# A change to a kernel

A Trainium2 kernel in raw Bass. Each change is traced through the code before it is run; then its result is given, and at the end why.

## The inputs

The reference program's inputs, by name, type and shape:

~~~text
x: float32 [8, 64, 256, 4]
x_txt: int32 [8, 77]
L0_tok_Wq_w: float32 [64, 64]
L0_tok_Wq_b: float32 [64]
L0_tok_Wk_w: float32 [64, 64]
L0_tok_Wk_b: float32 [64]
L0_tok_Wv_w: float32 [64, 64]
L0_tok_Wv_b: float32 [64]
L0_tok_w_bias: float32 [256, 256]
L0_tok_out_w: float32 [256, 256]
L0_tok_out_b: float32 [256]
L0_tok_ln_g: float32 [256]
L0_tok_ln_b: float32 [256]
L0_tok_local_mask: bool [256, 256]
L0_txt_emb_table: float32 [50257, 64]
L0_txt_conv_w: float32 [3, 64, 64]
L0_txt_conv_b: float32 [64]
L0_txt_spos0: float32 [64, 64]
L0_txt_spos1: float32 [64, 64]
L0_attn_q_proj_weight: float32 [256, 256]
L0_attn_k_proj_weight: float32 [256, 256]
L0_attn_v_proj_weight: float32 [256, 256]
L0_attn_o_proj_weight: float32 [256, 256]
L0_ffn_w_gate: int32 [768, 256]
L0_ffn_w_up: int32 [768, 256]
L0_ffn_w_down: int32 [256, 768]
~~~

## The kernel

This version passes the check below. Parts that the changes do not touch are left out, as marked.

~~~python
from contextlib import ExitStack
import numpy as np
import concourse.bass as bass
from concourse import mybir
B, F, L, H4, D = 8, 64, 256, 4, 64
MODEL = H4 * F
T = 77
S = L + T
HEADS, HD = 16, 16
HIDDEN = 768
P = 128
TILES = [(0, P), (P, P), (2 * P, T)]
KEND = [P, 2 * P, S]
QW = [S, S - P, T]
QOFF = [0, S, 2 * S - P]
PW = sum(QW)
CH = MODEL // P
HC = HIDDEN // P
SB = -(-S // 32)
EPS = 1e-5
STK_PARTS = 6
RUNS_Q = [(0, 3), (0, 2), (0, 1)]
RUNS_K = [(0, 3), (1, 2), (2, 1)]
STK = HD * STK_PARTS
MASKED = -1e30
LAST = B - 1
PAIRS = B // 2 - 1
REST_AFTER = [5, 6, 8, 9]
QK_AFTER = [3, 5, 6, 8]
DOWN_AFTER = [8, 9, 10]
PE_ORDER = "s0 s1 g0 u0 s2 w0 g1 u1 s3 g2 s4 u2 w1 g3 s5 u3 s6 g4 w2 u4 s7 g5 u5 w3".split()
ACT_ORDER = "e0 e1 t0 e2 h0 t1 e3 h1 t2 e4 h2 t3 e5 h3 e6 t4 h4 e7 t5 h5".split()
DVE_ORDER = "a0 h0 n0 h1 h2 n1 h3 h4 n2 h5 n3".split()
POOL_ORDER = "s0 s1 a0 s2 h0 s3 h1 s4 h2 s5 h3 s6 p0 h4 s7 h5 p1".split()
HSCALE = 2.0 ** -4
ARENA = 13706
MIX_AVG, MIX_NORM = 5, 7
LN_STEPS = 8
HH = HEADS // 2
SM = [unit for h in (0, HH)
      for unit in [(0, h, HH, 4), (1, h, 4, 2), (1, h + 4, 4, 2)] + [(2, h + 2 * i, 2, 1) for i in range(4)]]
SMH = len(SM) // 2
def build(nc, x_mix, x_flat, tokens, pos, wkv, wq, bq, bk, bv, wbt, maskt, outw, rows3,
          emb, convw, spos, wqkv_t, wo_t, rmask, wgu, wd, out):
    f32, bf16, f16 = mybir.dt.float32, mybir.dt.bfloat16, mybir.dt.float16
    i32, u8 = mybir.dt.int32, mybir.dt.uint8
    ALU, ACT, AX = mybir.AluOpType, mybir.ActivationFunctionType, mybir.AxisListType
    ctx = ExitStack()
    with ctx:
        def sb(name, shape, dt=f32):
            return ctx.enter_context(nc.sbuf_tensor(name, shape, dt))
        def sem(name):
            return ctx.enter_context(nc.semaphore(name))
        resid = sb("resid", [P, B, 3, MODEL])
        ident = sb("ident", [P, P])
        identb = sb("identb", [P, P], bf16)
        causal = sb("causal", [P, P], bf16)
        tok_sb = sb("tok_sb", [T, B], i32)
        nhalf = sb("nhalf", [P, 3])
        one = sb("one", [P, 1])
        arena = sb("arena", [P, ARENA])
        def carver():
            at = [0]
            def take(*dims, dt=f32, rows=P):
                words = int(np.prod(dims)) // (1 if dt == f32 else 2)
                part = arena[0:rows, at[0]:at[0] + words]
                at[0] += words
                assert at[0] <= ARENA
                part = part if dt == f32 else part.bitcast(dt)
                names = "abcd"[:len(dims)]
                return part.rearrange(f"p ({' '.join(names)}) -> p {' '.join(names)}", **dict(zip(names, dims)))
            return take
        early, late = carver(), carver()
        pos_sb = early(F, rows=T)
# ... lines 75 to 115 left out
        nm_a = sb("nm_a", [P, 3])
        rs_a = sb("rs_a", [P, 3])
        nb_a = sb("nb_a", [P, 3])
        xln = sb("xln", [P, 3, MODEL])
        xlnT = sb("xlnT", [P, CH, S])
        parts = sb("parts", [P, 3, 4, S], bf16)
# ... lines 122 to 124 left out
        QS, KS = ([x[:, :].rearrange("p (h t) -> p h t", h=HEADS) for x in xs2] for xs2 in (qstack, kstack))
        V = [sb(f"V{p}", [P, 3, HEADS, 32])[:, :, :, :] for p in range(2)]
# ... lines 127 to 134 left out
        OT = sb("OT", [P, 2, S])
# ... lines 136 to 139 left out
        nm_f = sb("nm_f", [P, 3])
        rs_f = sb("rs_f", [P, 3])
        nb_f = sb("nb_f", [P, 3])
        xlnf = late(3, MODEL)
        xfh = late(CH, S, dt=f16)
        xfl = late(CH, S, dt=f16)
# ... lines 146 to 157 left out
        bank = [ctx.enter_context(nc.psum_tensor(f"bank{i}", [P, 1024], f32)) for i in range(4)]
        half = [bank[0], bank[1]]
        PB = [bank[2][:, 0:512], bank[2][:, 512:1024]]
        TAIL = [(PB[0], PB[1]), (bank[0][:, 0:512], bank[0][:, 512:1024])]
        OB, MB = bank[3][:, 0:512], bank[3][:, 512:1024]
        TAIL_DOWN = [x[:, 0:MODEL] for x in (MB, OB, bank[1])]
        qk_dram = [nc.dram_tensor(f"qk_parts{p}", [2, CH, 3, P, S], bf16).ap() for p in range(2)]
        m_dram = [nc.dram_tensor(f"max_rows{p}", [2 * HH, S], bf16).ap() for p in range(2)]
# ... lines 166 to 176 left out
        def since(n, k):
            return not isinstance(n, int) or n >= k
        def before(n, k):
            return not isinstance(n, int) or n < k
        def prep_banks(n):
            return PB if since(n, 1) else [PB[1], MB]
        @block.sync
        def _(sp):
            def load(dst, src, name):
                sp.dma_start(dst, src).then_inc(s[name], 16)
            def load_x(n):
                load(xs[:, :, :], x_mix[bass.ds(n, 1)].rearrange("a p h l -> (a p) h l"), "x_loaded")
# ... lines 189 to 198 left out
            def next_batch(n):
                sp.wait_ge(s["q_mm"], n)
                load_x(n)
# ... lines 202 to 207 left out
            def store_parts(n, par):
                for part in range(3):
                    sp.wait_ge(s[f"part{part + 1}"], 4 * n + 4)
                    for qk, slot in enumerate((part, 2 - part)):
                        sp.dma_start(qk_dram[par][qk, :, slot].rearrange("c p t -> p c t"),
                                     parts[:, part, 2 * qk:2 * qk + 2, :]).then_inc(s["parts_stored"], 16)
# ... lines 214 to 225 left out
            def max_rows(n, par, hf):
                sp.wait_ge(s["mt_copied"], 2 * n + hf + 1)
                sp.dma_start(m_dram[hf], mT[hf][:, :]).then_inc(s["m_stored"], 16)
                sp.wait_ge(s["m_stored"], 16 * (2 * n + hf + 1))
                sp.dma_start(QS[par][STK:STK + 2, HH * hf:HH * hf + HH, :],
                             m_dram[hf].rearrange("(r h) t -> r h t", r=2)).then_inc(s[f"m_loaded{hf}"], 16)
            def store_out(n):
                sp.wait_ge(s["final_ready"], 3 * n + 3)
                sp.sem_inc(s["held_sync"], 1)
                for dst, src in ((out[bass.ds(n, 1), 0:L, :].rearrange("a (t p) m -> p (a t) m", p=P),
                                  ost[:, 0:2, :]),
                                 (out[bass.ds(n, 1), L:S, :].rearrange("a p m -> (a p) m"), ost[0:T, 2, :])):
                    sp.dma_start(dst, src).then_inc(s["out_stored"], 16)
            def step(n, par):
                max_rows(n, par, 0)
                if before(n, LAST):
                    store_parts(n + 1, 1 - par)
                if since(n, 2):
                    store_out(n - 2)
                max_rows(n, par, 1)
                if before(n, LAST):
                    load_stacks(n + 1, 1 - par, since(n, 1))
# ... lines 248 to 263 left out
        def _(pool):
            g = nc.gpsimd
            pool.dma_start(tok_sb[:, :], tokens).then_inc(s["loaded_tok"], 16)
            def load_xf(n):
                pool.dma_start(xf[:, :, :], x_flat[bass.ds(n, 1)].rearrange("a p t m -> (a p) t m")) \
                    .then_inc(s["xf_loaded"], 16)
# ... lines 270 to 298 left out
            def residual_in(n):
                pool.wait_ge(s["xf_loaded"], 16 * (n + 1))
                if since(n, 1):
                    pool.wait_ge(s["mix_norm"], MIX_NORM * (n - 1) + 1)
                g.tensor_tensor(xfb[:, :, :], xf[:, :, :], bias_row, ALU.add).then_inc(s["xfb_ready"], 1)
                if before(n, LAST):
                    pool.wait_ge(s["xfb_ready"], n + 1)
                    pool.sem_inc(s["held_pool"], 1)
                    load_xf(n + 1)
            def inverse_root(n, counted, count, dst, src, done):
                pool.wait_ge(s[counted], count)
                g.tensor_tensor(dst[:, :], src[:, :], nhalf[:, 0:src.shape[1]], ALU.pow).then_inc(s[done], 1)
            def norm_scales(n, ln, nm, ve, rs, nb, rstd, steps=LN_STEPS):
                inverse_root(n, ln, steps * (n + 1), rs, ve, rstd)
                pool.wait_ge(s[rstd], 2 * n + 1)
                g.tensor_tensor(nb[:, :], nm[:, :], rs[:, :], ALU.mult).then_inc(s[rstd], 1)
            def mix_scales(n):
                norm_scales(n, "mix_norm", nm_m, ve_m, rs_m, nb_m, "mix_rstd", MIX_NORM)
            def gain(n):
                pool.wait_ge(s["hn_ready"], 2 * (n + 1))
                g.tensor_tensor(hg[:, :, :], hn[:, :, :], gain_row, ALU.mult).then_inc(s["hg_ready"], 1)
                pool.wait_ge(s["hg_ready"], n + 1)
                g.tensor_tensor(resid[:, bass.ds(n, 1), 0:2, :].rearrange("p a t m -> p (a t) m"), hg[:, :, :],
                                shift_row, ALU.add).then_inc(s["resid_ready"], 1)
            def att_inverse_root(n):
                norm_scales(n, "att_ln", nm_a, ve_a, rs_a, nb_a, "att_rstd")
            def third_part(n, c):
                pool.wait_ge(s["part2"], 4 * n + c + 1)
                g.tensor_tensor(parts[:, 2, c, :], rest[:, c, :], parts[:, 1, c, :], ALU.subtract) \
                    .then_inc(s["part3"], 1)
            def keep_past(n, k):
                for kt, (_, rows) in enumerate(TILES):
                    pool.wait_ge(s["exp_done"], 24 * n + 3 * k + kt + 1)
                    pool.sem_inc(s["held_pool"], 1)
                    blk = probs[0:rows, k % 4, :, QOFF[kt]:QOFF[kt] + rows]
                    g.affine_select(out=blk, in_=blk, compare_op=ALU.is_ge, fill=0.0, base=0,
                                    pattern=[[0, 2], [1, rows]], channel_multiplier=-1) \
                        .then_inc(s["selected"], 1)
            def pack(n, c):
                pool.wait_ge(s["normed"], 4 * n + 2 * c + 2)
                if since(n, 1) and c == 0:
                    pool.wait_ge(s["oproj_mm"], 3 * n)
                g.tensor_tensor(OT[:, c, :], oh[:, 2 * c, :], oh[:, 2 * c + 1, :], ALU.add) \
                    .then_inc(s["packed"], 1)
            def low_half(n, c):
                pool.wait_ge(s["h_hi"], HC * n + c + 1)
                g.tensor_tensor(hTl[:, c, :], hh[:, c % 2, :], hTh[:, c, :], ALU.subtract) \
                    .then_inc(s["h_lo"], 1)
            def ffn_inverse_root(n):
                norm_scales(n, "ffn_ln", nm_f, ve_f, rs_f, nb_f, "ffn_rstd")
            residual_in(0)
            residual_in(1)
            mix_scales(0)
            def mix_step(n):
                gain(n - 2)
                residual_in(n)
                mix_scales(n - 1)
# ... lines 356 to 367 left out
            def step(n):
                if since(n, 1):
                    ffn_inverse_root(n - 1)
                if before(n, LAST):
                    pool.wait_ge(s["parts_stored"], 96 * (n + 1))
                    for c in range(4):
                        third_part(n + 1, c)
                for item in POOL_ORDER:
                    kind, k = item[0], int(item[1])
                    if kind == "s":
                        keep_past(n, k)
                    elif kind == "a":
                        if before(n, LAST - 1):
                            att_inverse_root(n + 2)
                    elif kind == "p":
                        pack(n, k)
                    elif since(n, 1):
                        low_half(n - 1, k)
            step(0)
# ... lines 387 to 395 left out
        def _(act):
# ... lines 397 to 411 left out
            def key_exps(n):
                for t in range(2):
                    act.wait_ge(s["kv_mm"], 2 * n + t + 1)
                    if since(n, 1) and t == 0:
                        act.wait_ge(s["nd_mm"], 2 * n)
                    kv = half[0][:, 512 * t:512 * t + 512].rearrange("p (h w) -> p h w", h=2)
                    a.activation(ekv[:, t, 1, :].rearrange("p (h w) -> p h w", h=2), kv[:, :, 0:P], ACT.Exp) \
                        .then_inc(s["ek_ready"], 1)
# ... lines 420 to 429 left out
            def denominators(n):
                for c in range(CH):
                    act.wait_ge(s["nd_mm"], 2 * n + c + 1)
                    if since(n, 1) and c == 0:
                        act.wait_ge(s["mix_avg"], MIX_AVG * n)
                    a.activation(rden[:, c, :], half[1][:, 512 * c + L:512 * c + 2 * L], ACT.Copy,
                                 scale=ebk2[:, 0:1]).then_inc(s["den_ready"], 1)
            def mix_apply(n):
                act.wait_ge(s["mix_rstd"], 2 * (n + 1))
                if since(n, 1):
                    act.wait_ge(s["hg_ready"], n)
                for t in range(2):
                    a.activation(hn[:, t, :], hpre[:, t, :], ACT.Identity, bias=nb_m[:, t:t + 1],
                                 scale=rs_m[:, t:t + 1]).then_inc(s["hn_ready"], 1)
            def mix_step(n):
                denominators(n)
                key_exps(n + 1)
                if since(n, 2):
                    mix_apply(n - 2)
                query_gate(n + 1)
            act.wait_ge(s["consts_ready"], 8)
            def cast_ffn_weights(k):
                act.wait_ge(s["loaded_ffw"], 48)
                dst, src = ((wgu_sb[:, 0], stage_gu[:, 0]), (wgu_sb[:, 1], stage_gu[:, 1]), (wd_sb[:, :, :], stage_d))[k]
                a.copy(dst, src).then_inc(s["ffw_cast"], 1)
            key_exps(0)
            query_gate(0)
            for n in range(2):
                mix_step(n)
            act.wait_ge(s["text_dve"], 11)
            a.activation(selx[:, :, :, :], selx[:, :, :, :], ACT.Exp).then_inc(s["text_act"], 1)
            mix_step(2)
            def xt_copy(n):
                act.wait_ge(s["xt_tr"], n + 1)
                if since(n, 1):
                    act.wait_ge(s["v_mm"], 3 * n)
                for c in range(CH):
                    a.copy(xlnT[:, c, :], prep_banks(n)[c][:, 0:S]).then_inc(s["xt_copied"], 1)
            def first_parts(n, c):
                act.wait_ge(s["qk_mm"], 4 * n + c + 1)
                if since(n, 1) and c == 0:
                    act.wait_ge(s["parts_stored"], 96 * n)
                a.copy(parts[:, 0, c, :], prep_banks(n)[c % 2][:, 0:S]).then_inc(s["part1"], 1)
            def second_parts(n, c):
                act.wait_ge(s["rest_ready"], 4 * n + c + 1)
                a.copy(parts[:, 1, c, :], rest[:, c, :]).then_inc(s["part2"], 1)
            def v_copy(n, par, t):
                r = TILES[t][1]
                act.wait_ge(s["v_mm"], 3 * n + t + 1)
                if since(n, 2) and t == 0:
                    act.wait_ge(s["pv_mm"], 4 * (n - 1))
                for b in range(2):
                    a.copy(V[par].rearrange("p t (c b j) w -> p t c b j w", b=2, j=4)
                           [0:r, t, :, b, :, HD * b:HD * b + HD],
                           prep_banks(n)[t % 2][0:r, 0:MODEL].rearrange("p (c b j w) -> p c b j w", c=2, b=2, j=4)[:, :, b]) \
                        .then_inc(s["v_copied"], 1)
            def chunk(n, c):
                first_parts(n, c)
                second_parts(n, c)
            def mt_copy(n, hf):
                act.wait_ge(s["mt_tr"], 2 * n + hf + 1)
                if since(n, 1):
                    act.wait_ge(s["m_stored"], 16 * (2 * n + hf - 1))
                a.copy(mT[hf][:, :], OB[0:2 * HH, :].bitcast(bf16)[:, 0:S]).then_inc(s["mt_copied"], 1)
            def norm_apply(n, rs, nb, rstd, applied, dst):
                act.wait_ge(s[rstd], 2 * n + 2)
                act.sem_inc(s["held_act"], 1)
                for t in range(3):
                    a.activation(dst[:, t, :], resid[:, bass.ds(n, 1), t, :].rearrange("p a m -> p (a m)"),
                                 ACT.Identity, bias=nb[:, t:t + 1], scale=rs[:, t:t + 1]).then_inc(s[applied], 1)
            def att_apply(n):
                if since(n, 1):
                    act.wait_ge(s["xt_tr"], n)
                norm_apply(n, rs_a, nb_a, "att_rstd", "att_applied", xln)
            def ffn_apply(n):
                if since(n, 1):
                    act.wait_ge(s["fxt_tr"], n)
                norm_apply(n, rs_f, nb_f, "ffn_rstd", "ffn_applied", xlnf)
            def exps(n, k):
                if since(n, 1) or k >= 4:
                    act.wait_ge(s["pv_mm"], 4 * n + k // 2 - 1)
                for kt, (_, rows) in enumerate(TILES):
                    act.wait_ge(s["st_mm"], 16 * n + 2 * k + (1 if kt == 0 else 2))
                    off = 0 if kt < 2 else QW[1]
                    src = half[min(kt, 1)][0:rows, :].rearrange("p (h w) -> p h w", h=2)[:, :, off:off + QW[kt]]
                    a.activation(probs[0:rows, k % 4, :, QOFF[kt]:QOFF[kt] + QW[kt]], src, ACT.Exp,
                                 scale=HD ** -0.5).then_inc(s["exp_done"], 1)
            def fx_high(n):
                act.wait_ge(s["fxt_tr"], n + 1)
                if since(n, 1):
                    act.wait_ge(s["up_mm"], HC * n)
                a.copy(xfh[:, :, :], bank[2][:, :].rearrange("p (c w) -> p c w", c=2)[:, :, 0:S]) \
                    .then_inc(s["fx_hi"], 1)
            def gate_tanh(n, c, src=PB[0]):
                act.wait_ge(s["gate_mm"], HC * n + c + 1)
                if since(n, 1) or c >= 2:
                    act.wait_ge(s["a_ready"], HC * n + c - 1)
                a.activation(tg[:, c % 2, :], src[:, 0:S], ACT.Tanh, scale=0.5 / 127.0).then_inc(s["tanh_done"], 1)
            def h_high(n, c):
                act.wait_ge(s["h_ready"], HC * n + c + 1)
                if since(n, 1) and c == 0:
                    act.wait_ge(s["down_mm"], 3 * n)
                a.copy(hTh[:, c, :], hh[:, c % 2, :]).then_inc(s["h_hi"], 1)
            def step(n, par):
                if before(n, LAST):
                    att_apply(n + 1)
                    xt_copy(n + 1)
                    chunk(n + 1, 0)
                if since(n, 1):
                    ffn_apply(n - 1)
                if before(n, LAST):
                    chunk(n + 1, 1)
                mt_copy(n, 0)
                if before(n, LAST):
                    chunk(n + 1, 2)
                    chunk(n + 1, 3)
                    for t in range(3):
                        v_copy(n + 1, 1 - par, t)
                mt_copy(n, 1)
                if since(n, 1):
                    fx_high(n - 1)
                for item in ACT_ORDER:
                    kind, k = item[0], int(item[1])
                    if kind == "e":
                        exps(n, k)
                    elif since(n, 1):
                        (gate_tanh if kind == "t" else h_high)(n - 1, k)
            mix_step(3)
            att_apply(0)
            denominators(4)
            key_exps(5)
            xt_copy(0)
            mix_apply(2)
            query_gate(5)
            chunk(0, 0)
            chunk(0, 1)
            denominators(5)
            key_exps(6)
            chunk(0, 2)
            chunk(0, 3)
            mix_apply(3)
            query_gate(6)
            act.wait_ge(s["stack_ones"], 8)
            for t in range(3):
                v_copy(0, 0, t)
            mix_step(6)
            cast_ffn_weights(0)
            denominators(7)
            mix_apply(5)
            cast_ffn_weights(1)
            mix_apply(6)
            cast_ffn_weights(2)
            mix_apply(7)
            act.wait_ge(s["ffw_cast"], 3)
            step(0, 0)
            step(1, 1)
            with act.Fori(1, PAIRS) as i:
                step(2 * i, 0)
                step(2 * i + 1, 1)
            step(B - 2, 0)
            step(LAST, 1)
            ffn_apply(LAST)
            fx_high(LAST)
            for c in range(HC + 1):
                if c < HC:
                    gate_tanh(LAST, c, TAIL[c % 2][0])
                if c:
                    h_high(LAST, c - 1)
        @block.vector
        def _(dve):
            v = nc.vector
            v.memset(resid[:, :, 2, :], 0.0).then_inc(s["text_dve"], 1)
            v.memset(xcT[0:F, :, 0:2], 0.0).then_inc(s["text_dve"], 1)
            v.memset(xcT[F:F + 1, :, :], 1.0).then_inc(s["text_dve"], 1)
            dve.wait_ge(s["loaded_wb"], 32)
            v.tensor_tensor(wbm[:, :, :], wb_sb[:, :, :], mask_sb[:, :, :], ALU.mult).then_inc(s["mix_consts"], 1)
            xe = resid[0:T, :, 2, 0:F]
            x1 = resid[0:T, :, 2, 2 * F:3 * F]
            def text_embed():
                dve.wait_ge(s["loaded_text"], 64)
                dve.wait_ge(s["gathered"], 16 * B)
                dve.wait_ge(s["text_dve"], 3)
                v.scalar_tensor_tensor(out=xe, in0=emb_sb[:, :, :], scalar=float(F) ** 0.5,
                                       in1=pos_sb[:, :].unsqueeze(1).to_broadcast([T, B, F]),
                                       op0=ALU.mult, op1=ALU.add).then_inc(s["text_dve"], 1)
            def text_columns():
                dve.wait_ge(s["text_tr"], 1)
                for k, b in enumerate((PB[1], MB)):
                    v.tensor_copy(xcT[0:F, 4 * k:4 * k + 4, 2:T + 2],
                                  b[0:F, 0:4 * T].rearrange("p (b t) -> p b t", b=4)) \
                        .then_inc(s["text_dve"], 1)
            def text_softmax_in():
                dve.wait_ge(s["text_mm"], 1)
                v.tensor_copy(x1, PB[1][0:T, :].rearrange("p (n f) -> p n f", n=B)).then_inc(s["text_dve"], 1)
                dve.wait_ge(s["text_dve"], 7)
                v.tensor_reduce(smx[:, 0, :], xe, axis=AX.X, op=ALU.max).then_inc(s["text_dve"], 1)
                v.tensor_reduce(smx[:, 1, :], x1, axis=AX.X, op=ALU.max).then_inc(s["text_dve"], 1)
                dve.wait_ge(s["text_dve"], 9)
                for k, src in enumerate((xe, x1)):
                    v.tensor_tensor(selx[:, k, :, :], src, smx[:, k, :].unsqueeze(2).to_broadcast([T, B, F]),
                                    ALU.subtract).then_inc(s["text_dve"], 1)
            def text_softmax_out():
                dve.wait_ge(s["text_act"], 1)
                v.tensor_reduce(ssum[:, :, :], selx[:, :, :, :], axis=AX.X, op=ALU.add) \
                    .then_inc(s["text_dve"], 1)
                dve.wait_ge(s["text_dve"], 12)
                v.reciprocal(srec[:, :, :], ssum[:, :, :]).then_inc(s["text_dve"], 1)
                dve.wait_ge(s["text_dve"], 13)
                v.tensor_tensor(selx[:, :, :, :], selx[:, :, :, :],
                                srec[:, :, :].unsqueeze(3).to_broadcast([T, 2, B, F]), ALU.mult) \
                    .then_inc(s["text_dve"], 1)
            def text_selectors():
                for k, b in enumerate((PB[1], MB)):
                    dve.wait_ge(s["text_tr"], 2 + k)
                    v.tensor_copy(selT[:, k, :, :], b[:, 0:4 * T].rearrange("p (b t) -> p b t", b=4)) \
                        .then_inc(s["text_dve"], 1)
            def text_positions():
                for odd, bank_ in enumerate((PB[1], MB)):
                    dve.wait_ge(s["text_mm"], 2 + odd)
                    v.tensor_copy(resid[0:T, :, 2, :].rearrange("p (m o) (k w f) -> p o k m w f", o=2, k=2, w=2)
                                  [:, odd, :, :, 1, :],
                                  bank_[0:T, :].rearrange("p (k m f) -> p k m f", k=2, m=B // 2)) \
                        .then_inc(s["text_dve"], 1)
            def mix_kv(n, t):
                dve.wait_ge(s["ek_ready"], 2 * n + t + 1)
                kv = half[0][:, 512 * t:512 * t + 512].rearrange("p (h w) -> p h w", h=2)
                v.tensor_tensor(ekv[:, t, 0, :].rearrange("p (h w) -> p h w", h=2),
                                ekv[:, t, 1, :].rearrange("p (h w) -> p h w", h=2), kv[:, :, P:2 * P],
                                ALU.mult).then_inc(s["ekv_ready"], 1)
            def mix_divide(n, c):
                dve.wait_ge(s["den_ready"], 2 * n + c + 1)
                v.reciprocal(rden[:, c, :], rden[:, c, :]).then_inc(s["mix_avg"], 1)
            def mix_average(n, c):
                dve.wait_ge(s["mix_avg"], MIX_AVG * n + 2 * c + 1)
                v.scalar_tensor_tensor(out=yr[:, c, :], in0=rden[:, c, :], scalar=ebk[:, 0:1],
                                       in1=half[1][:, 512 * c:512 * c + L],
                                       op0=ALU.mult, op1=ALU.mult).then_inc(s["mix_avg"], 1)
            def mix_gate(n):
                dve.wait_ge(s["mix_avg"], MIX_AVG * n + 4)
                dve.wait_ge(s["sg_ready"], n + 1)
                if since(n, 1):
                    dve.wait_ge(s["mixout_mm"], n)
                v.scalar_tensor_tensor(out=yT[:, :, :], in0=yr[:, :, :], scalar=bvh[:, 0:1], in1=sg[:, :, :],
                                       op0=ALU.add, op1=ALU.mult).then_inc(s["mix_avg"], 1)
            def mix_norm(n):
# ... lines 675 to 687 left out
                dve.wait_ge(s["mix_norm"], MIX_NORM * n + 5)
                v.tensor_scalar(nm_m[:, :], mv_m[:, :, 0], -1.0, None, ALU.mult).then_inc(s["mix_norm"], 1)
                v.tensor_scalar(ve_m[:, :], mv_m[:, :, 1], EPS, None, ALU.add).then_inc(s["mix_norm"], 1)
            dve.wait_ge(s["loaded_mixw"], 80)
            v.tensor_scalar(bvh[:, :], bv_sb[:, :], 0.5, None, ALU.mult).then_inc(s["mix_consts"], 1)
            v.memset(mx[:, :, :], 0.0).then_inc(s["mix_consts"], 1)
            v.memset(MB[:, S:32 * SB], 1.0).then_inc(s["mix_consts"], 1)
            dve.wait_ge(s["mix_consts"], 4)
            dve.wait_ge(s["ew_ready"], 4)
            def mix_step(n, text_first=None, text_last=None):
                for c in range(CH):
                    mix_divide(n, c)
                    if before(n, LAST):
                        mix_kv(n + 1, c)
                    mix_average(n, c)
                mix_gate(n)
                if text_first:
                    text_first()
                if since(n, 1):
                    mix_norm(n - 1)
                if text_last:
                    text_last()
# ... lines 710 to 716 left out
            def norm_stats(n, name, stats, mv, nm, ve):
# ... lines 718 to 725 left out
                dve.wait_ge(s[name], base + 6)
                v.tensor_scalar(nm[:, :], mv[:, :, 0], -1.0, None, ALU.mult).then_inc(s[name], 1)
                v.tensor_scalar(ve[:, :], mv[:, :, 1], EPS, None, ALU.add).then_inc(s[name], 1)
            def att_stats(n):
                dve.wait_ge(s["resid_ready"], n + 1)
                dve.sem_inc(s["held_dve"], 1)
                if since(n, 1):
                    dve.wait_ge(s["att_applied"], 3 * n)
                dve.sem_inc(s["held_dve"], 1)
                norm_stats(n, "att_ln", st_a, mv_a, nm_a, ve_a)
            def take_rest(n, c):
                dve.wait_ge(s["part1"], 4 * n + c + 1)
                if since(n, 1):
                    dve.wait_ge(s["part3"], 4 * n + c - 3)
                v.tensor_tensor(rest[:, c, :], prep_banks(n)[c % 2][:, 0:S], parts[:, 0, c, :], ALU.subtract) \
                    .then_inc(s["rest_ready"], 1)
            def row_max(n, u):
                t, h0, nh, per = SM[u]
                rows = TILES[t][1]
                dve.wait_ge(s["row_max_mm"], len(SM) * n + u + 1)
                src = half[u % 2][0:rows, :].rearrange("p (h w) -> p h w", h=nh)[:, :, 0:KEND[t]]
                v.tensor_reduce(mx[0:rows, t, h0:h0 + nh], src, axis=AX.X, op=ALU.max).then_inc(s["row_max"], 1)
            def split_max(n, hf):
                dve.wait_ge(s["row_max"], len(SM) * n + SMH * (hf + 1))
                if since(n, 1):
                    dve.wait_ge(s["mt_tr"], 2 * n + hf - 1)
                m = mx[:, :, HH * hf:HH * hf + HH]
                v.tensor_scalar(mhl[:, :, hf, 0, :], m, -1.0, None, ALU.mult).then_inc(s["maxima_ready"], 1)
                dve.wait_ge(s["maxima_ready"], 4 * n + 2 * hf + 1)
                v.scalar_tensor_tensor(out=mhl[:, :, hf, 1, :], in0=m, scalar=-1.0, in1=mhl[:, :, hf, 0, :],
                                       op0=ALU.mult, op1=ALU.subtract).then_inc(s["maxima_ready"], 1)
            def add_attention(n, t):
                rows = TILES[t][1]
                dve.wait_ge(s["oproj_mm"], 3 * n + (2 if t < 2 else 3))
                src = (MB[:, 0:MODEL], MB[:, MODEL:2 * MODEL], OB[:, 0:MODEL])[t]
                r = resid[0:rows, bass.ds(n, 1), t, :].rearrange("p a m -> p (a m)")
                v.tensor_tensor(r, r, src[0:rows, :], ALU.add).then_inc(s["attn_added"], 1)
# ... lines 763 to 777 left out
            def ffn_stats(n):
                dve.wait_ge(s["attn_added"], 3 * n + 3)
                dve.sem_inc(s["held_dve"], 1)
                if since(n, 1):
                    dve.wait_ge(s["ffn_applied"], 3 * n)
                dve.sem_inc(s["held_dve"], 1)
                norm_stats(n, "ffn_ln", st_f, mv_f, nm_f, ve_f)
            def fx_low(n):
                dve.wait_ge(s["fx_hi"], n + 1)
                if since(n, 1):
                    dve.wait_ge(s["up_mm"], HC * n)
                v.tensor_tensor(xfl[:, :, :], bank[2][:, :].rearrange("p (c w) -> p c w", c=2)[:, :, 0:S],
                                xfh[:, :, :], ALU.subtract).then_inc(s["fx_lo"], 1)
            def hidden(n, c, banks=PB):
                dve.wait_ge(s["tanh_done"], HC * n + c + 1)
                v.scalar_tensor_tensor(out=ag[:, c % 2, :], in0=tg[:, c % 2, :], scalar=1.0, in1=banks[0][:, 0:S],
                                       op0=ALU.add, op1=ALU.mult).then_inc(s["a_ready"], 1)
                dve.wait_ge(s["a_ready"], HC * n + c + 1)
                dve.wait_ge(s["up_mm"], HC * n + c + 1)
                if since(n, 1) or c >= 2:
                    dve.wait_ge(s["h_lo"], HC * n + c - 1)
                v.scalar_tensor_tensor(out=hh[:, c % 2, :], in0=ag[:, c % 2, :], scalar=HSCALE / (2 * 127.0 ** 2),
                                       in1=banks[1][:, 0:S], op0=ALU.mult, op1=ALU.mult).then_inc(s["h_ready"], 1)
            def finish(n, t, banks=None):
                if since(n, 1) and t == 0:
                    dve.wait_ge(s["out_stored"], 32 * n)
                rows = TILES[t][1]
                dve.wait_ge(s["down_mm"], 3 * n + (2 if t < 2 else 3))
                src = (banks or (MB[:, 0:MODEL], MB[:, MODEL:2 * MODEL], OB[:, 0:MODEL]))[t]
                v.scalar_tensor_tensor(out=ost[0:rows, t, :], in0=src[0:rows, :], scalar=1.0 / (127.0 * HSCALE),
                                       in1=resid[0:rows, bass.ds(n, 1), t, :].rearrange("p a m -> p (a m)"),
                                       op0=ALU.mult, op1=ALU.add).then_inc(s["final_ready"], 1)
            def step(n):
                for u in range(2, len(SM)):
                    row_max(n, u)
                    if u == SMH - 1:
                        split_max(n, 0)
                    if before(n, LAST) and u in REST_AFTER:
                        take_rest(n + 1, REST_AFTER.index(u))
                    if since(n, 1):
                        if u == 4:
                            add_attention(n - 1, 0)
                            add_attention(n - 1, 1)
                        if u == 5:
                            add_attention(n - 1, 2)
                            ffn_stats(n - 1)
                    if since(n, 2):
                        if u == 11:
                            finish(n - 2, 0)
                            finish(n - 2, 1)
                        if u == 12:
                            finish(n - 2, 2)
                split_max(n, 1)
                if since(n, 1):
                    fx_low(n - 1)
                for item in DVE_ORDER:
                    kind, k = item[0], int(item[1])
                    if kind == "n":
                        if k == 3 and before(n, LAST):
                            row_max(n + 1, 0)
                            row_max(n + 1, 1)
                        normalise(n, k)
                    elif kind == "a":
                        if before(n, LAST - 1):
                            att_stats(n + 2)
                    elif since(n, 1):
                        hidden(n - 1, k)
            text_positions()
            dve.wait_ge(s["text_dve"], 18)
            att_stats(0)
            mix_step(3)
            def rests(c0):
                take_rest(0, c0)
                take_rest(0, c0 + 1)
            mix_step(4, lambda: rests(0))
            mix_step(5, lambda: rests(2))
            mix_step(6)
            mix_step(LAST)
            mix_norm(LAST)
            att_stats(1)
            dve.wait_ge(s["loaded_attw"], 48)
            row_max(0, 0)
            row_max(0, 1)
            step(0)
            step(1)
            with dve.Fori(2, B - 2) as n:
                step(n)
            step(B - 2)
            step(LAST)
            for t in range(3):
                add_attention(LAST, t)
            ffn_stats(LAST)
            for t in range(3):
                finish(B - 2, t)
            fx_low(LAST)
            for c in range(HC):
                hidden(LAST, c, TAIL[c % 2])
            for t in range(3):
                finish(LAST, t, TAIL_DOWN)
        @block.tensor
        def _(pe):
            mm, tr = nc.tensor.matmul, nc.tensor.transpose
            def text_transpose():
                pe.wait_ge(s["consts_ready"], 8)
                pe.wait_ge(s["text_dve"], 4)
                for n in range(B):
                    last = tr((PB[1], MB)[n // 4][0:F, T * (n % 4):T * (n % 4) + T], resid[0:T, n, 2, 0:F], ident[0:T, 0:T])
                last.then_inc(s["text_tr"], 1)
            def text_convolve():
                pe.wait_ge(s["loaded_text"], 64)
                pe.wait_ge(s["text_dve"], 6)
                for n in range(B):
                    for tap in range(3):
                        last = mm(PB[1][0:T, n * F:(n + 1) * F], xcT[:, n, tap:tap + T], conv_sb[:, tap, :],
                                  start=(tap == 0), stop=(tap == 2))
                last.then_inc(s["text_mm"], 1)
            def text_transpose_selectors():
                pe.wait_ge(s["text_dve"], 14)
                for k, b in enumerate((PB[1], MB)):
                    for m in range(B // 2):
                        last = tr(b[:, T * m:T * m + T], selx[:, k, 2 * m:2 * m + 2, :].rearrange("p n f -> p (n f)"),
                                  ident[0:T, 0:T])
                    last.then_inc(s["text_tr"], 1)
            def text_soft_positions():
                pe.wait_ge(s["text_dve"], 16)
                for odd, bank_ in enumerate((PB[1], MB)):
                    r0 = F * odd
                    for k in range(2):
                        for m in range(B // 2):
                            o = F * (B // 2 * k + m)
                            last = mm(bank_[0:T, o:o + F], selT[r0:r0 + F, k, m, :], spos_sb[r0:r0 + F, k, :],
                                      start=True, stop=True)
                    last.then_inc(s["text_mm"], 1)
            def key_value(n):
                pe.wait_ge(s["x_loaded"], 16 * (n + 1))
                for t in range(2):
                    if since(n, 1):
                        pe.wait_ge(s["ekv_ready"], 2 * n)
                    for h in range(2):
                        last = mm(half[0][:, 512 * t + 256 * h:512 * t + 256 * h + 256],
                                  xs[:, h, P * t:P * t + P], wkv_sb[:, :], start=True, stop=True)
                    last.then_inc(s["kv_mm"], 1)
            def queries(n):
                if since(n, 1):
                    pe.wait_ge(s["tq_ready"], n)
                for h in range(2):
                    last = mm(PB[0][:, L * h:L * h + L], wq_sb[:, :], xs[:, h, :], start=True, stop=True)
                last.then_inc(s["q_mm"], 1)
            def averages(n):
                pe.wait_ge(s["ekv_ready"], 2 * n + 2)
                for c in range(CH):
                    if since(n, 1):
                        pe.wait_ge(s["mix_avg"], MIX_AVG * (n - 1) + 2 * c + 2)
                    for nd in range(2):
                        for t in range(2):
                            last = mm(half[1][:, 512 * c + L * nd:512 * c + L * nd + L],
                                      ekv[:, t, nd, P * c:P * c + P], ew[:, t, :], start=(t == 0), stop=(t == 1))
                    last.then_inc(s["nd_mm"], 1)
            def mix_project(n):
                pe.wait_ge(s["mix_avg"], MIX_AVG * (n + 1))
                if since(n, 1):
                    pe.wait_ge(s["mix_norm"], MIX_NORM * (n - 1) + 1)
                for t in range(2):
                    for c in range(CH):
                        last = mm(OB[:, MODEL * t:MODEL * t + MODEL], yT[:, c, P * t:P * t + P], outw_sb[:, c, :],
                                  start=(c == 0), stop=(c == CH - 1))
                last.then_inc(s["mixout_mm"], 1)
            def mix_step(n):
                averages(n)
                key_value(n + 1)
                if since(n, 1):
                    mix_project(n - 1)
                queries(n + 1)
            pe.wait_ge(s["loaded_mixw"], 80)
            key_value(0)
            queries(0)
            pe.wait_ge(s["ew_ready"], 4)
            mix_step(0)
            pe.wait_ge(s["loaded_outw"], 16)
            text_transpose()
            mix_step(1)
            text_convolve()
            mix_step(2)
            text_transpose_selectors()
            def transpose_tokens(src, name, banks=PB):
                for t, (t0, rows) in enumerate(TILES):
                    for c in range(CH):
                        last = tr(banks[c][:, t0:t0 + rows], src[0:rows, t, P * c:P * c + P], ident[0:rows, 0:rows])
                last.then_inc(s[name], 1)
            def att_transpose(n):
                pe.wait_ge(s["att_applied"], 3 * (n + 1))
                if since(n, 3):
                    pe.wait_ge(s["h_ready"], HC * (n - 2))
                if since(n, 1):
                    pe.wait_ge(s["v_copied"], 6 * n)
                if not since(n, 2):
                    pe.wait_ge(s["text_dve"], 18)
                    pe.wait_ge(s["tq_ready"], B if n == 1 else 1)
                transpose_tokens(xln, "xt_tr", prep_banks(n))
# ... lines 977 to 1022 left out
            def scores_transposed(n, par, k):
                for kt, (t0, rows) in enumerate(TILES):
                    if kt < 2:
                        if k == 0:
# ... lines 1027 to 1030 left out
                    for i in range(2):
                        o = 512 * i + off
                        last = mm(half[min(kt, 1)][0:rows, o:o + QW[kt]], KS[par][0:STK + 2, 2 * k + i, t0:t0 + rows],
                                  QS[par][0:STK + 2, 2 * k + i, t0:S], start=True, stop=True)
                    if kt != 1:
                        last.then_inc(s["st_mm"], 1)
            def weighted_values(n, par, g):
                pe.wait_ge(s["selected"], 24 * n + 6 * (g + 1))
                if g >= 2:
                    pe.wait_ge(s["normed"], 4 * n + g - 1)
                elif g == 0:
                    pe.wait_ge(s["mt_copied"], 2 * n + 2)
                for kt, (t0, rows) in enumerate(TILES):
                    for j in range(4):
                        h = 4 * g + j
                        last = mm((OB, MB)[g % 2][32 * j:32 * j + 32, t0:S], V[par][0:rows, kt, h, :],
                                  probs[0:rows, (h // 2) % 4, h % 2, QOFF[kt]:QOFF[kt] + QW[kt]],
                                  start=(kt == 0), stop=(kt == 2))
                last.then_inc(s["pv_mm"], 1)
            def out_project(n, t):
                t0, rows = TILES[t]
                pe.wait_ge(s["normed"], 4 * n + 4)
                pe.wait_ge(s["packed"], 2 * n + 2)
                dst = (MB[:, 0:MODEL], MB[:, MODEL:2 * MODEL], OB[:, 0:MODEL])[t]
                for c in range(2):
                    last = mm(dst[0:rows, :], OT[:, c, t0:t0 + rows], wo_sb[:, c, :], start=(c == 0), stop=(c == 1))
                last.then_inc(s["oproj_mm"], 1)
            def ffn_transpose(n):
                pe.wait_ge(s["ffn_applied"], 3 * (n + 1))
                if not before(n, LAST):
                    pe.wait_ge(s["h_ready"], HC * n)
                else:
                    pe.wait_ge(s["v_copied"], 6 * B if isinstance(n, int) and n == B - 2 else 6 * (n + 3))
                transpose_tokens(xlnf, "fxt_tr")
            def ffn_product(n, c, gu, dst):
                for kc in range(CH):
                    for x in (xfh, xfl):
                        last = mm(dst[:, 0:S], wgu_sb[:, gu, kc, P * c:P * c + P], x[:, kc, :],
                                  start=(kc == 0 and x is xfh), stop=(kc == CH - 1 and x is xfl))
                last.then_inc(s[("gate_mm", "up_mm")[gu]], 1)
            def gate(n, c):
                if c == 0:
                    pe.wait_ge(s["fx_lo"], n + 1)
                else:
                    pe.wait_ge(s["a_ready"], HC * n + c)
                ffn_product(n, c, 0, PB[0])
            def up(n, c):
                if c:
                    pe.wait_ge(s["h_ready"], HC * n + c)
                ffn_product(n, c, 1, PB[1])
            def down_products(dst, t, c):
                t0, rows = TILES[t]
                for x in (hTh, hTl):
                    last = mm(dst[0:rows, :], x[:, c, t0:t0 + rows], wd_sb[:, c, :],
                              start=(c == 0 and x is hTh), stop=(c == HC - 1 and x is hTl))
                return last
            def down(n, t):
                if t == 0:
                    pe.wait_ge(s["h_hi"], HC * (n + 1))
                    pe.wait_ge(s["h_lo"], HC * (n + 1))
                    pe.wait_ge(s["attn_added"], 3 * (n + 2))
                if t == 2 and before(n, B - 2):
                    pe.wait_ge(s["mt_copied"], 2 * (n + 2) + 1)
                dst = (MB[:, 0:MODEL], MB[:, MODEL:2 * MODEL], OB[:, 0:MODEL])[t]
                for c in range(HC):
                    last = down_products(dst, t, c)
                last.then_inc(s["down_mm"], 1)
            def first_maxima(n, par, turns):
                pe.wait_ge(s[f"stacked{par}"], 16 * (len(RUNS_Q) + len(RUNS_K)) * turns)
                scores_for_max(n, par, 0)
                scores_for_max(n, par, 1)
            def step(n, par, next_turns):
                for u in range(2, len(SM)):
                    scores_for_max(n, par, u)
                    if before(n, LAST):
                        if u == 2:
                            att_transpose(n + 1)
                        if u in QK_AFTER:
                            query_key(n + 1, QK_AFTER.index(u))
                    if since(n, 1):
                        if u == 3:
                            out_project(n - 1, 0)
                            out_project(n - 1, 1)
                        if u == 4:
                            out_project(n - 1, 2)
                    if u == SMH + 1:
                        transpose_max(n, 0)
                    if since(n, 2) and u in DOWN_AFTER:
                        down(n - 2, DOWN_AFTER.index(u))
                    if before(n, LAST) and u in (11, 12):
                        values(n + 1, u - 11)
                if before(n, LAST):
                    values(n + 1, 2)
                transpose_max(n, 1)
                if since(n, 1):
                    ffn_transpose(n - 1)
                for item in PE_ORDER:
                    kind, k = item[0], int(item[1])
                    if kind == "s":
                        if k in (0, 4):
                            pe.wait_ge(s[f"m_loaded{k // 4}"], 16 * (n + 1))
                        scores_transposed(n, par, k)
                    elif kind == "w":
                        if k == 3 and before(n, LAST):
                            first_maxima(n + 1, 1 - par, next_turns)
                        weighted_values(n, par, k)
                    elif since(n, 1):
                        (gate if kind == "g" else up)(n - 1, k)
            text_soft_positions()
            mix_step(3)
            averages(4)
            key_value(5)
            att_transpose(0)
            mix_project(3)
            queries(5)
            pe.wait_ge(s["loaded_attw"], 48)
            query_key(0, 0)
            query_key(0, 1)
            averages(5)
            key_value(6)
            query_key(0, 2)
            query_key(0, 3)
            mix_project(4)
            queries(6)
            for t in range(3):
                values(0, t)
            mix_step(6)
            averages(LAST)
            mix_project(LAST - 1)
            mix_project(LAST)
            pe.wait_ge(s["stack_ones"], 8)
            pe.wait_ge(s["mix_norm"], MIX_NORM * LAST + 1)
            first_maxima(0, 0, 1)
            step(0, 0, 1)
            step(1, 1, 2)
            with pe.Fori(1, PAIRS) as i:
                step(2 * i, 0, i + 1)
                step(2 * i + 1, 1, i + 2)
            step(B - 2, 0, B // 2)
            step(LAST, 1, None)
            for t in range(3):
                out_project(LAST, t)
            for t in range(3):
                down(B - 2, t)
            ffn_transpose(LAST)
            for c in range(HC + 1):
                if c < HC:
                    if c == 0:
                        pe.wait_ge(s["fx_lo"], B)
                    elif c >= 2:
                        pe.wait_ge(s["a_ready"], HC * LAST + c - 1)
                    ffn_product(LAST, c, 0, TAIL[c % 2][0])
# ... lines 1183 to 1194 left out
def kernel(**inputs):
# ... lines 1196 to 1200 left out
    def halves(w):
        return w.T.reshape(-1, P, w.shape[0]).transpose(1, 0, 2)
    def two_heads(*ws):
        top = [m for w in ws for m in (w.T, z)]
        low = [m for w in ws for m in (z, w.T)]
        return np.concatenate([np.concatenate(top, 1), np.concatenate(low, 1)], 0)
    def by_column(w):
        return w.reshape(CH, HH, HD, MODEL).transpose(0, 2, 1, 3).reshape(MODEL, MODEL)
    def column(b):
        return np.concatenate([b, b]).reshape(P, 1)
    depth = F // 2
    angle = np.arange(T, dtype=np.float32)[:, None] * \
        (np.float32(1.0) / np.float32(2500) ** (np.arange(depth, dtype=np.float32)[None, :] / np.float32(depth)))
    pos = np.concatenate([np.sin(angle), np.cos(angle)], -1).astype(np.float32)
    conv = np.concatenate([x["L0_txt_conv_w"].transpose(1, 0, 2), np.zeros((1, 3, F), np.float32)], 0)
    conv[F, 2, :] = x["L0_txt_conv_b"]
    wo = x["L0_attn_o_proj_weight"].T.reshape(2, 2, 4, HD, MODEL).transpose(2, 1, 3, 0, 4)
    rmask = (np.arange(P)[:, None] // HD % 2 == np.arange(2)[None, :]).astype(np.float32)
    xm = x["x"]
    arrays = dict(
# ... lines 1221 to 1226 left out
        outw=x["L0_tok_out_w"].reshape(CH, P, MODEL).transpose(1, 0, 2),
        rows3=np.broadcast_to(np.stack([x["L0_tok_out_b"], x["L0_tok_ln_g"], x["L0_tok_ln_b"]])[None],
                              (P, 3, MODEL)),
        emb=x["L0_txt_emb_table"], convw=conv,
# ... lines 1231 to 1239 left out
    for name, a in arrays.items():
# ... lines 1241 to 1243 left out
        args.append(nc.dram_tensor(f"in_{name}", a.shape, dt, kind="ExternalInput").ap())
    args.append(nc.dram_tensor("out", (B, S, MODEL), mb.dt.float32, kind="ExternalOutput").ap())
# ... lines 1246 to 1249 left out
~~~

## The check

Each version is built for the chip and then run in the instruction-level simulator with its race detector on. The run must end, and the outputs must be finite and agree with the reference within bounds. A version can fail by a data race, a semaphore race, a deadlock, NaN or inf, wrong values, a read of memory that it has not written, or a refusal by the build. The simulator fills memory that was never written with NaN and refuses most reads of bytes that still belong to an earlier tile.

## Change 1, to the kernel above

~~~diff
--- before.py
+++ after.py
@@ -29,7 +29,9 @@
 QK_AFTER = [3, 5, 6, 8]
 DOWN_AFTER = [8, 9, 10]
 PE_ORDER = "s0 s1 g0 u0 s2 w0 g1 u1 s3 g2 s4 u2 w1 g3 s5 u3 s6 g4 w2 u4 s7 g5 u5 w3".split()
-ACT_ORDER = "e0 e1 t0 e2 h0 t1 e3 h1 t2 e4 h2 t3 e5 h3 e6 t4 h4 e7 t5 h5".split()
+ACT_ORDER = "e0 e1 t0 e2 h0 t1 e3 h1 t2 a0 e4 h2 t3 e5 a1 h3 e6 t4 a2 h4 e7 t5 h5".split()
+ACT_MAX_AFTER = 1
+ACT_FFN_AFTER = 2
 DVE_ORDER = "a0 h0 n0 h1 h2 n1 h3 h4 n2 h5 n3".split()
 POOL_ORDER = "s0 s1 a0 s2 h0 s3 h1 s4 h2 s5 h3 s6 p0 h4 s7 h5 p1".split()
 HSCALE = 2.0 ** -4
@@ -491,20 +493,20 @@
                 if since(n, 1):
                     act.wait_ge(s["m_stored"], 16 * (2 * n + hf - 1))
                 a.copy(mT[hf][:, :], OB[0:2 * HH, :].bitcast(bf16)[:, 0:S]).then_inc(s["mt_copied"], 1)
-            def norm_apply(n, rs, nb, rstd, applied, dst):
+            def norm_apply(n, tiles, rs, nb, rstd, applied, dst):
                 act.wait_ge(s[rstd], 2 * n + 2)
                 act.sem_inc(s["held_act"], 1)
-                for t in range(3):
+                for t in tiles:
                     a.activation(dst[:, t, :], resid[:, bass.ds(n, 1), t, :].rearrange("p a m -> p (a m)"),
                                  ACT.Identity, bias=nb[:, t:t + 1], scale=rs[:, t:t + 1]).then_inc(s[applied], 1)
-            def att_apply(n):
+            def att_apply(n, tiles=range(3)):
                 if since(n, 1):
                     act.wait_ge(s["xt_tr"], n)
-                norm_apply(n, rs_a, nb_a, "att_rstd", "att_applied", xln)
+                norm_apply(n, tiles, rs_a, nb_a, "att_rstd", "att_applied", xln)
             def ffn_apply(n):
                 if since(n, 1):
                     act.wait_ge(s["fxt_tr"], n)
-                norm_apply(n, rs_f, nb_f, "ffn_rstd", "ffn_applied", xlnf)
+                norm_apply(n, range(3), rs_f, nb_f, "ffn_rstd", "ffn_applied", xlnf)
             def exps(n, k):
                 if since(n, 1) or k >= 4:
                     act.wait_ge(s["pv_mm"], 4 * n + k // 2 - 1)
@@ -532,17 +534,15 @@
                 a.copy(hTh[:, c, :], hh[:, c % 2, :]).then_inc(s["h_hi"], 1)
             def step(n, par):
                 if before(n, LAST):
-                    att_apply(n + 1)
                     xt_copy(n + 1)
-                    chunk(n + 1, 0)
-                if since(n, 1):
-                    ffn_apply(n - 1)
+                for c in range(4):
+                    if before(n, LAST):
+                        chunk(n + 1, c)
+                    if since(n, 1) and c == ACT_FFN_AFTER:
+                        ffn_apply(n - 1)
+                    if c == ACT_MAX_AFTER:
+                        mt_copy(n, 0)
                 if before(n, LAST):
-                    chunk(n + 1, 1)
-                mt_copy(n, 0)
-                if before(n, LAST):
-                    chunk(n + 1, 2)
-                    chunk(n + 1, 3)
                     for t in range(3):
                         v_copy(n + 1, 1 - par, t)
                 mt_copy(n, 1)
@@ -552,6 +552,9 @@
                     kind, k = item[0], int(item[1])
                     if kind == "e":
                         exps(n, k)
+                    elif kind == "a":
+                        if before(n, LAST - 1):
+                            att_apply(n + 2, (k,))
                     elif since(n, 1):
                         (gate_tanh if kind == "t" else h_high)(n - 1, k)
             mix_step(3)
@@ -580,6 +583,7 @@
             mix_apply(6)
             cast_ffn_weights(2)
             mix_apply(7)
+            att_apply(1)
             act.wait_ge(s["ffw_cast"], 3)
             step(0, 0)
             step(1, 1)
@@ -842,10 +846,11 @@
                             att_stats(n + 2)
                     elif since(n, 1):
                         hidden(n - 1, k)
-            text_positions()
-            dve.wait_ge(s["text_dve"], 18)
-            att_stats(0)
-            mix_step(3)
+            def text_out():
+                text_positions()
+                dve.wait_ge(s["text_dve"], 18)
+                att_stats(0)
+            mix_step(3, None, text_out)
             def rests(c0):
                 take_rest(0, c0)
                 take_rest(0, c0 + 1)
@@ -1136,8 +1141,11 @@
                         weighted_values(n, par, k)
                     elif since(n, 1):
                         (gate if kind == "g" else up)(n - 1, k)
+            averages(3)
+            key_value(4)
+            mix_project(2)
             text_soft_positions()
-            mix_step(3)
+            queries(4)
             averages(4)
             key_value(5)
             att_transpose(0)
~~~

### Trace

1. The hunks, in order.
- Constants: ACT_ORDER gains a0, a1 and a2. ACT_MAX_AFTER = 1 and ACT_FFN_AFTER = 2 are new.
- `norm_apply`/`att_apply` take a tile list. This touches xln, resid, rs_a/nb_a, att_applied and held_act.
- ACT `step` loses its leading att_apply(n+1). mt_copy(n,0) now follows chunk 1 and ffn_apply(n-1) follows chunk 2.
- ACT order items `a` call att_apply(n+2,(k,)).
- The ACT prologue gains att_apply(1) before step(0).
- DVE: text_positions and att_stats(0) become `text_last` of mix_step(3).
- PE: averages(3), key_value(4) and mix_project(2) come before text_soft_positions, and queries(4) comes after.

2. Is every att_apply issued exactly once? The prologue issues 0 and 1. Steps n = 0..5 issue 2..7, because `before(n, LAST - 1)` is n < 6. In the Fori, i = 1, 2 gives n = 2..5, so resid indices are 4..7 and inside B = 8. step(6) and step(7) issue none. att_applied reaches 24, and each batch adds 3 in order 0, 1, 2. `(k,)` holds an int, so `nb[:, t:t + 1]` stays static. Count closed.

3. Can a0 overwrite xln while PE still reads batch n+1? att_apply(n+2) waits `s["xt_tr"], n` with n+2. For n = 0 that is 2, reached by att_transpose(1) at u == 2 of PE step 0. For n = 3 it is 5, from att_transpose(4) in PE step 3. For n = 5 it is 7, from att_transpose(6). The same wait heads each of the three pieces. Closed.

4. Are rs_a and nb_a stable over three pieces that now lie apart? Pool writes them for batch m after `att_ln` reaches 8(m+1). att_stats(m) on DVE waits att_applied 3m before computing. While a1 and a2 of batch n+2 are outstanding, att_applied is below 3(n+3), so att_stats(n+3) cannot pass. It is in DVE step n+1 anyway. Both nb_a and rs_a are complete at att_rstd 2(n+2)+2, which each piece waits for. Closed by `dve.wait_ge(s["att_applied"], 3 * n)`.

5. Does a0 form a cycle before e4? ACT a0 of step n needs Pool's a0, which follows keep_past 0 and 1 and needs exp_done up to k = 1. e0 and e1 precede a0 on ACT. Pool also needs DVE's a0, which follows split_max(n,1) and fx_low(n-1). The latter needs fx_hi from fx_high, which ACT issues before its order list. att_stats(n+2) needs att_applied 3(n+2). For n = 0 that is 6, supplied by the prologue's att_apply(1). For n = 3 it is 15, given by ACT step 2. None of these waits for e4. Closed.

6. Does att_apply(1) in the prologue stall? It needs xt_tr 1 and att_rstd 4. DVE att_stats(1) follows mix_norm(LAST), which needs mix_project(7) and earlier Pool work, not ACT step 0. The old step(0) issued the same apply at its head. Pool's call of att_inverse_root(1) is among omitted lines; nothing printed between the old and new places on ACT supplies Pool.

7. Does resid change under the earlier read? att_apply(n+2) reads batch n+2. Its producers are joined through resid_ready and att_stats, and the text columns through text_dve 18 before att_stats(0) on DVE. add_attention(n+2) writes it after oproj_mm of that batch, which follows its transpose and so att_applied. No overlap.

8. att_apply(n+1) no longer stands at the head of ACT step n, so att_applied no longer implies ACT finished step n-1. Can att_transpose(n+1) hit PB while gate_tanh(n-2,5) reads it? For n+1 ≥ 3 it waits h_ready 6(n-1). hidden(n-2,5) waits for its tanh_done first, so both ACT and DVE reads are over. fx_low and fx_high precede gates through fx_lo, since DVE takes fx_hi first. For batch 2 there were no gates in step 0, and v_copied 12 covers V reads. For batch 1, text_dve 18, tq_ready 8 and v_copied 6 cover the prologue readers. Closed by explicit waits.

9. Reordered ACT step, middle trip n = 3. mt_copy(3,0) needs mt_tr 7. PE gives it at u = 8 after query_key(4,3). The bank reuse there follows the rests of chunk 1, which DVE takes at u = 6, after part1 of chunk 1. ACT does chunk 1 first. split_max(3,0) comes at u = 6. down(1,2) at u = 10 waits mt_copied 7, which ACT now gives before ffn_apply. chunk 2 needs DVE u = 8. ffn_apply(2) needs ffn_rstd 6, from Pool's first item in step 3 and DVE's ffn_stats at u = 5. ffn_stats itself needs ffn_applied 6 from step 2. ffn_transpose(2) comes after transpose_max(3,1), and ACT reaches ffn_apply before v_copy and mt_copy 1. No cycle.

10. End trips. Step 0 skips ffn. In step 7 the loop over c runs without chunks: mt_copy(7,0) after c = 1, ffn_apply(6) after c = 2, then mt_copy(7,1). Each mt_copy still occurs once. xlnf reuse is held by fxt_tr; the arena late side is written later than before, never earlier.

11. PE prologue. averages(3) needs ekv_ready 8 from DVE mix_step(2). key_value(4) needs ekv_ready 8. mix_project(2) needs mix_avg 15 and mix_norm 8, both from mix_step(2). text_soft_positions then needs text_dve 16, also from earlier DVE text work. It writes PB[1] and MB, while mix_project writes OB and queries(4) writes PB[0], all different banks. queries(4) needs tq_ready 4.

12. DVE mix_step(3) now runs first. mix_divide needs den_ready 7 and 8, from averages(3), now ahead of the text matmuls. mix_kv(4) needs ek_ready 9, from key_value(4). mix_gate(3) needs mixout_mm 3, which PE now issues before the text matmuls. mix_norm(2) uses that projection too. text_out then needs text_mm 2 and 3. ACT reaches att_apply(0) only after mix_step(3), whose query_gate(4) needs queries(4), not text_out. att_transpose(0) writes PB[1] and MB after text_dve 18. No cycle in printed code.

13. Does the late text work break a buffer? Part of mix_norm and Pool's prologue between gain(0) and att_inverse_root(0), plus the early weight loads of sync, are omitted. Whether a load into shared arena bytes is ordered against selT's later read cannot be settled there. Printed waits of `text_soft_positions` and `text_positions` name text_dve or text_mm, whose counts keep their meaning.

14. held_act now rises three times per batch; no printed wait uses it. No operand changes engine or memory.

15. The riskiest new access is the split write of xln by a0..a2 against PE's transpose. It is closed by `act.wait_ge(s["xt_tr"], n)`, with att_applied protecting the scales. The remaining doubt is the omitted prologue. The forecast is that the version passes.

Verdict before the run: it passes the check (chance of passing: 86 in 100).

### Result

The version passed the check.

## Why change 1 passed

A near version deadlocked:

~~~text
DeadlockException: Deadlock detected!
simulate(): machine quiescent with 12 timeline(s) still parked — deadlock:
  Core 0: ACT waits for PE, PE waits for ACT.
  The program has branches, so an instruction said to be still to come may never run.
  Core 0: ACT is stuck at I-1358 (EventSemaphore, just before kernel.py:469): xt_tr (Sem139) is 1 and must be >= 2. PE I-4116 (Matmult, kernel.py:969) would add 1, but comes 7 instructions after I-4109, where PE is stuck; 4 more instructions would add to it.
[cut]
~~~

From that version to this one:

~~~diff
--- before.py
+++ after.py
@@ -554,6 +554,6 @@
                         exps(n, k)
                     elif kind == "a":
-                        if before(n, LAST):
-                            att_apply(n + 1, (k,))
+                        if before(n, LAST - 1):
+                            att_apply(n + 2, (k,))
                     elif since(n, 1):
                         (gate_tanh if kind == "t" else h_high)(n - 1, k)
@@ -584,4 +584,5 @@
             cast_ffn_weights(2)
             mix_apply(7)
+            att_apply(1)
             act.wait_ge(s["ffw_cast"], 3)
             step(0, 0)
~~~

The change takes att_apply(n+1) off the head of ACT's `step`, yet `xt_copy(n + 1)` stays there, ahead of the order list. It waits `s["xt_tr"]` for n+2. PE adds that count in `att_transpose(n + 1)`, which first waits `s["att_applied"], 3 * (n + 2)` in effect. So batch n+1 must be applied before ACT enters step n.

Two lines keep this: `att_apply(n + 2, (k,))` in the order list applies one step ahead, and `att_apply(1)` before `step(0, 0)` starts the chain. On entry to step 0 att_applied is 6; on entry to step n it is 3(n+2), up to 24.

The near version had `att_apply(n + 1, (k,))` and no `att_apply(1)`. In step 0 att_applied stood at 3. ACT stopped with xt_tr 1, needing 2, likely at the wait in xt_copy(1). PE stopped at I-4109, before I-4116 which would add the 1, likely at the att_applied wait for 6. The apply lay behind ACT's own wait: a cycle. ACT is one in-order instruction stream. The deciding rule comes from the code's waits, and the message shows the cycle.

The trace in hindsight. The forecast was right. Step 2 with step 3 carries it: batches 0 and 1 in the prologue, 2 to 7 in steps 0 to 5, xt_tr waits met by the transpose of the same step. The cycle the near run shows was never asked about: no step traces xt_copy(n+1) at the head against att_transpose(n+1); step 5 names att_apply(1) only for att_stats. Step 14 is false: "held_act now rises three times per batch". att_apply raises it once for batches 0 and 1, three times for 2 to 7, and ffn_apply adds one for each batch. Steps 6 and 13 rested on left-out prologue lines; the pass settles their doubts for the simulator. The chip was not run.

To carry over. When a producer call moves later within an engine's step, check every wait left ahead of it on that engine: if another engine meets that wait only after the moved call, the call must still be issued ahead of that wait, for example by running it a step ahead with the prologue issuing the first one.
